# Attention block: q and k projections split and moved in the batch hand-over, double-buffered normalised input, value lag cut from 13 to 12

A Trainium2 kernel in raw Bass, reviewed for correctness before it was run.

## The reference

~~~python
import numpy as np
import jax
import jax.numpy as jnp
def _softmax(x, axis=-1):
    return jax.nn.softmax(x, axis=axis)
def _gelu(x):
    return jax.nn.gelu(x, approximate=True)
def _silu(x):
    return jax.nn.silu(x)
def _sigmoid(x):
    return jax.nn.sigmoid(x)
def _layernorm(x, axis=-1, eps=1e-05):
    m = jnp.mean(x, axis=axis, keepdims=True)
    v = jnp.var(x, axis=axis, keepdims=True)
    return (x - m) / jnp.sqrt(v + eps)
def _scatter_add(tgt, idx, src, axis=0):
    return tgt.at[idx].add(src)
def _segment_sum(src, seg, n):
    return jax.ops.segment_sum(src, seg, n)
kernel_name = 'mk_conv_seq_d1_conv_nchw256_r2_2ba782'
def setup_inputs(seed: int=0):
    np.random.seed(seed)
    _w = jnp.asarray
    def _rec_inputs():
        import jax
        import jax.numpy as jnp
        _gk = jax.random.key(seed)
        x = -0.0002928 + 1 * jax.random.normal(jax.random.fold_in(_gk, 1), (4, 128, 32, 32), jnp.float32)
        return x
    x = _rec_inputs()
    def _L0_conv_setup():
        import jax, jax.numpy as jnp
        import numpy as np
        GN_GROUPS = 8
        GN_EPS = 1e-05
        def _group_norm(x, w, b):
            B, C, H, W = x.shape
            g = x.reshape(B, GN_GROUPS, C // GN_GROUPS, H * W)
            mean = g.mean(axis=(2, 3), keepdims=True)
            var = g.var(axis=(2, 3), keepdims=True)
            g = (g - mean) * jax.lax.rsqrt(var + GN_EPS)
            h = g.reshape(B, C, H * W)
            return h * w[None, :, None] + b[None, :, None]
        key = jax.random.key(seed)
        ks = jax.random.split(key, 11)
        B, C, H, W = (4, 128, 32, 32)
        s = 1.0 / np.sqrt(C)
        inp = {'x': jax.random.normal(ks[0], (B, C, H, W), dtype=jnp.float32), 'gn_w': jnp.ones((C,), jnp.float32), 'gn_b': jnp.zeros((C,), jnp.float32), 'qw': jax.random.normal(ks[1], (C, C), jnp.float32) * s, 'qb': jnp.zeros((C,), jnp.float32), 'kw': jax.random.normal(ks[2], (C, C), jnp.float32) * s, 'kb': jnp.zeros((C,), jnp.float32), 'vw': jax.random.normal(ks[3], (C, C), jnp.float32) * s, 'vb': jnp.zeros((C,), jnp.float32), 'pw': jax.random.normal(ks[4], (C, C), jnp.float32) * s, 'pb': jnp.zeros((C,), jnp.float32)}
        return inp
    _L0_conv_all = _L0_conv_setup()
    _L0_conv_in = {k: v for k, v in _L0_conv_all.items() if k in ('gn_w', 'gn_b', 'qw', 'qb', 'kw', 'kb', 'vw', 'vb', 'pw', 'pb')}
    del _L0_conv_all
    return {'x': x, 'L0_conv_gn_w': _L0_conv_in['gn_w'], 'L0_conv_gn_b': _L0_conv_in['gn_b'], 'L0_conv_qw': _L0_conv_in['qw'], 'L0_conv_qb': _L0_conv_in['qb'], 'L0_conv_kw': _L0_conv_in['kw'], 'L0_conv_kb': _L0_conv_in['kb'], 'L0_conv_vw': _L0_conv_in['vw'], 'L0_conv_vb': _L0_conv_in['vb'], 'L0_conv_pw': _L0_conv_in['pw'], 'L0_conv_pb': _L0_conv_in['pb']}
def reference(x, L0_conv_gn_w, L0_conv_gn_b, L0_conv_qw, L0_conv_qb, L0_conv_kw, L0_conv_kb, L0_conv_vw, L0_conv_vb, L0_conv_pw, L0_conv_pb):
    import jax
    import jax.numpy as jnp
    def _L0_conv_ref(x, gn_w, gn_b, qw, qb, kw, kb, vw, vb, pw, pb):
        import jax, jax.numpy as jnp
        import numpy as np
        GN_GROUPS = 8
        GN_EPS = 1e-05
        def _group_norm(x, w, b):
            B, C, H, W = x.shape
            g = x.reshape(B, GN_GROUPS, C // GN_GROUPS, H * W)
            mean = g.mean(axis=(2, 3), keepdims=True)
            var = g.var(axis=(2, 3), keepdims=True)
            g = (g - mean) * jax.lax.rsqrt(var + GN_EPS)
            h = g.reshape(B, C, H * W)
            return h * w[None, :, None] + b[None, :, None]
        B, C, H, W = x.shape
        h = _group_norm(x, gn_w, gn_b)
        q = jnp.einsum('oc,bcn->bon', qw, h) + qb[None, :, None]
        k = jnp.einsum('oc,bcn->bon', kw, h) + kb[None, :, None]
        v = jnp.einsum('oc,bcn->bon', vw, h) + vb[None, :, None]
        attn = jnp.einsum('bcn,bcm->bnm', q, k) / jnp.sqrt(jnp.asarray(C, x.dtype))
        attn = jax.nn.softmax(attn, axis=-1)
        out = jnp.einsum('bnm,bcm->bcn', attn, v)
        out = jnp.einsum('oc,bcn->bon', pw, out) + pb[None, :, None]
        return x + out.reshape(B, C, H, W)
    def _gn(v, G=32, eps=1e-05):
        B_, C_, H_, W_ = v.shape
        g = v.reshape(B_, G, C_ // G, H_, W_)
        m = jnp.mean(g, axis=(2, 3, 4), keepdims=True)
        s = jnp.var(g, axis=(2, 3, 4), keepdims=True)
        return ((g - m) / jnp.sqrt(s + eps)).reshape(v.shape)
    def _ln_c(v, eps=1e-06):
        m = jnp.mean(v, axis=1, keepdims=True)
        s = jnp.var(v, axis=1, keepdims=True)
        return (v - m) / jnp.sqrt(s + eps)
    def _ln_t(v, eps=1e-05):
        m = jnp.mean(v, axis=-1, keepdims=True)
        s = jnp.var(v, axis=-1, keepdims=True)
        return (v - m) / jnp.sqrt(s + eps)
    def _to_tokens(v):
        B_, C_, H_, W_ = v.shape
        return v.reshape(B_, C_, H_ * W_).transpose(0, 2, 1)
    def _from_tokens(t, like):
        B_, C_, H_, W_ = like.shape
        return t.transpose(0, 2, 1).reshape(B_, C_, H_, W_)
    x = _L0_conv_ref(x, L0_conv_gn_w, L0_conv_gn_b, L0_conv_qw, L0_conv_qb, L0_conv_kw, L0_conv_kb, L0_conv_vw, L0_conv_vb, L0_conv_pw, L0_conv_pb)
    return x
_drawn_inputs = setup_inputs
def setup_inputs(seed=0):
    import zlib
    import numpy as np
    out = dict(_drawn_inputs(seed))
    spreads = {'L0_conv_gn_w': (1.0, 0.2),
     'L0_conv_gn_b': (0.0, 0.1),
     'L0_conv_qb': (0.0, 0.734),
     'L0_conv_kb': (0.0, 0.8),
     'L0_conv_vb': (0.0, 0.1),
     'L0_conv_pb': (0.0, 0.1)}
    factors = {}
    for name, (base, spread) in spreads.items():
        noise = np.random.default_rng([zlib.crc32(name.encode()), seed]).standard_normal(out[name].shape)
        drawn = base * np.exp(spread * noise) if base else spread * noise
        out[name] = jnp.asarray(drawn.astype(out[name].dtype))
    for name, factor in factors.items():
        out[name] = (out[name] * factor).astype(out[name].dtype)
    return out
~~~

## The kernel before

This version passed the check below.

~~~python
from contextlib import ExitStack
import concourse.bass as bass
from concourse import mybir
from concourse.alu_op_type import AluOpType as ALU
F32 = mybir.dt.float32
F32R = mybir.dt.float32r
ACT = mybir.ActivationFunctionType
AX = mybir.AxisListType
P = 128
Q = 32
NQ = P // Q
GROUPS = 8
EPS = 1e-5
BANK = 512
LAG = 13
AHEAD = 2
RING = 3
def build(nc, x, gn_w, gn_b, qw, qb, kw, kb, vw, vb, pw, pb, out):
    B, C, N = x.shape
    CH = N // P
    KT = CH
    CQ = CH * Q
    HALVES = N // BANK
    PT = KT // 2
    GC = BANK // P
    VP = 4
    VT = KT // VP
    SCALE = float(C) ** -0.5
    CPG = C // GROUPS
    STEPS = B * CH
    assert C == P and HALVES == 2 and 2 * NQ == CH and 2 * CQ == BANK and CQ * PT == N
    with ExitStack() as ctx:
        def sb(name, shape, dt=F32):
            return ctx.enter_context(nc.sbuf_tensor(name, shape, dt))
        def psum(name, shape):
            return ctx.enter_context(nc.psum_tensor(name, shape, F32))
        def sem(name):
            return ctx.enter_context(nc.semaphore(name))
        x_sb = sb("x_sb", [P, B, N])
        w_nat = sb("w_nat", [P, 4, P])
        rows = sb("rows", [6, P])
        cols = sb("cols", [P, 6])
        GNW, GNB, QB, KB, VB, PB = range(6)
        qb_scaled = sb("qb_scaled", [P, 1])
        out_bias = sb("out_bias", [P, 1])
        ident = sb("ident", [P, P])
        group_mean = sb("group_mean", [P, P])
        minus_half = sb("minus_half", [P, 1])
        warm = sb("warm", [P, 1])
        wqk_hi = sb("wqk_hi", [P, 2, P], F32R)
        wqk_lo = sb("wqk_lo", [P, 2, P], F32R)
        pwT = sb("pwT", [P, P])
        wpv = sb("wpv", [P, P])
        bn = sb("bn", [P, HALVES, 6])
        chan = sb("chan", [P, 2])
        gmean = sb("gmean", [P, 1])
        dmean = sb("dmean", [P, 1])
        cvar = sb("cvar", [P, 1])
        gvar = sb("gvar", [P, 1])
        rstd = sb("rstd", [P, 1])
        gscale = sb("gscale", [P, 1])
        gms = sb("gms", [P, 1])
        gshift = sb("gshift", [P, 1])
        h = sb("h", [P, N])
        h_hi = sb("h_hi", [P, N], F32R)
        h_lo = sb("h_lo", [P, N], F32R)
        qk_hi = sb("qk_hi", [P, 2, N], F32R)
        qk_lo = sb("qk_lo", [P, 2, N], F32R)
        v_hi = sb("v_hi", [P, 2, KT, P], F32R)
        v_lo = sb("v_lo", [P, 2, KT, P], F32R)
        negmax = sb("negmax", [P, CH])
        den = sb("den", [P, CH])
        rden = sb("rden", [P, 2, CH])
        probs = sb("probs", [P, 2, N])
        blocks = sb("blocks", [P, 2, NQ, KT, CH, Q])
        pT = sb("pT", [P, NQ, KT, CQ])
        p_hi = sb("p_hi", [P, RING, PT, CQ], F32R)
        p_lo = sb("p_lo", [P, RING, PT, CQ], F32R)
        rden_bc = sb("rden_bc", [P, N])
        normed = sb("normed", [P, 2, BANK])
        S = psum("S", [P, 2, N])
        ACC = psum("ACC", [P, NQ, CQ])
        BC = psum("BC", [P, BANK])
        VT_PS = psum("VT_PS", [P, BANK])
        w_psum = [S[:, n // 2, BANK * (n % 2):BANK * (n % 2) + P] for n in range(4)]
        x0_loaded, xs_loaded, w_loaded, rows_loaded = map(sem, ("x0_loaded", "xs_loaded", "w_loaded", "rows_loaded"))
        ident_ready, gm_ready, half_ready = map(sem, ("ident_ready", "gm_ready", "half_ready"))
        cols_psum, cols_ready, qbs_ready = map(sem, ("cols_psum", "cols_ready", "qbs_ready"))
        wT_psum, wqk_hi_ready, wqk_lo_ready = map(sem, ("wT_psum", "wqk_hi_ready", "wqk_lo_ready"))
        pwT_ready, wpv_psum, wpv_ready = map(sem, ("pwT_ready", "wpv_psum", "wpv_ready"))
        bias_psum, bias_ready = map(sem, ("bias_psum", "bias_ready"))
        bn_ready, chan_ready, gmean_psum, gmean_ready = map(sem, ("bn_ready", "chan_ready", "gmean_psum", "gmean_ready"))
        dmean_ready, cvar_ready, gvar_psum, gvar_ready = map(sem, ("dmean_ready", "cvar_ready", "gvar_psum", "gvar_ready"))
        rstd_ready, gscale_ready, gms_ready, gshift_ready = map(sem, ("rstd_ready", "gscale_ready", "gms_ready", "gshift_ready"))
        h_ready, h_hi_ready, h_lo_ready, resid_ready = map(sem, ("h_ready", "h_hi_ready", "h_lo_ready", "resid_ready"))
        qk_psum, qk_hi_ready, qk_lo_ready = map(sem, ("qk_psum", "qk_hi_ready", "qk_lo_ready"))
        v_psum, v_hi_ready, v_lo_ready = map(sem, ("v_psum", "v_hi_ready", "v_lo_ready"))
        scores_psum, negmax_ready, probs_ready, blocks_ready = map(sem, ("scores_psum", "negmax_ready", "probs_ready", "blocks_ready"))
        moved = [sem(f"moved{a}") for a in range(NQ)]
        MOVED = 16 * NQ
        p_hi_ready, p_lo_ready, part_done = map(sem, ("p_hi_ready", "p_lo_ready", "part_done"))
        rden_ready, bc_psum, bc_ready = map(sem, ("rden_ready", "bc_psum", "bc_ready"))
        normed_ready, out_ready, stored = map(sem, ("normed_ready", "out_ready", "stored"))
        block = ctx.enter_context(nc.Block())
        @block.sync
        def _(sp):
            sp.dma_start(x_sb[:, 0, :], x[0]).then_inc(x0_loaded, 16)
            for n, v in enumerate((gn_w, gn_b, qb, kb, vb, pb)):
                sp.dma_start(rows[n:n + 1, :], v.rearrange("(a c) -> a c", a=1)).then_inc(rows_loaded, 16)
            for n, w in enumerate((qw, kw, vw, pw)):
                sp.dma_start(w_nat[:, n, :], w).then_inc(w_loaded, 16)
            sp.dma_start(x_sb[:, 1:B, :], x[1:B].rearrange("b c n -> c b n")).then_inc(xs_loaded, 16)
            for b in range(B + 1):
                if b < B:
                    sp.wait_ge(blocks_ready, CH * (b + 1))
                    for a in range(NQ):
                        if b > 0:
                            sp.wait_ge(p_hi_ready, CH * (b - 1) + 2 * (a + 1))
                            sp.wait_ge(p_lo_ready, CH * (b - 1) + 2 * (a + 1))
                        for j in range(NQ):
                            sp.dma_start(pT[Q * j:Q * (j + 1), a].rearrange("p t n -> p (t n)"),
                                         blocks[Q * a:Q * (a + 1), b % 2, j].rearrange("p t c q -> p (t c q)"))\
                              .then_inc(moved[a], 16)
                if b > 0:
                    sp.wait_ge(out_ready, 2 * b)
                    sp.dma_start(out[b - 1], x_sb[:, b - 1, :]).then_inc(stored, 16)
            sp.wait_ge(stored, 16 * B)
        @block.tensor
        def _(pe):
            def group_means(b):
                pe.wait_ge(chan_ready, b + 1)
                pe.matmul(BC[:, 0:1], group_mean[:, :], chan[:, 0:1], start=True, stop=True).then_inc(gmean_psum, 1)
            def group_vars(b):
                pe.wait_ge(cvar_ready, b + 1)
                pe.matmul(BC[:, 2:3], group_mean[:, :], cvar[:, :], start=True, stop=True).then_inc(gvar_psum, 1)
            def project(b, w):
                if b > 0:
                    pe.wait_ge(probs_ready, CH * b - 1 + w)
                pe.wait_ge(h_hi_ready, b + 1)
                for f in range(HALVES):
                    cs = slice(BANK * f, BANK * (f + 1))
                    pe.matmul(S[:, w, cs], wqk_hi[:, w, :], h_hi[:, cs], start=True, stop=False)
                    pe.matmul(S[:, w, cs], wqk_lo[:, w, :], h_hi[:, cs], start=False, stop=False)
                pe.wait_ge(h_lo_ready, b + 1)
                for f in range(HALVES):
                    cs = slice(BANK * f, BANK * (f + 1))
                    last = pe.matmul(S[:, w, cs], wqk_hi[:, w, :], h_lo[:, cs], start=False, stop=True)
                last.then_inc(qk_psum, 1)
            def scores(c):
                b, i = c // CH, c % CH
                if i == 0:
                    pe.wait_ge(qk_hi_ready, 2 * (b + 1))
                    pe.wait_ge(qk_lo_ready, 2 * (b + 1))
                if c >= 2:
                    pe.wait_ge(probs_ready, c - 1)
                qs = slice(P * i, P * (i + 1))
                for f in range(HALVES):
                    ks = slice(BANK * f, BANK * (f + 1))
                    pe.matmul(S[:, c % 2, ks], qk_hi[:, 0, qs], qk_hi[:, 1, ks], start=True, stop=False)
                    pe.matmul(S[:, c % 2, ks], qk_hi[:, 0, qs], qk_lo[:, 1, ks], start=False, stop=False)
                for f in range(HALVES):
                    ks = slice(BANK * f, BANK * (f + 1))
                    last = pe.matmul(S[:, c % 2, ks], qk_lo[:, 0, qs], qk_hi[:, 1, ks], start=False, stop=True)
                last.then_inc(scores_psum, 1)
            def value_part(m):
                b, n = m // CH, m % CH
                a, half = n // 2, n % 2
                if n == 0:
                    pe.wait_ge(v_hi_ready, VP * (b + 1))
                    pe.wait_ge(v_lo_ready, VP * (b + 1))
                if n % 4 == 0 and b > 0:
                    pe.wait_ge(normed_ready, 2 * (b - 1) + n // 4 + 1)
                pe.wait_ge(p_hi_ready, m + 1)
                pe.wait_ge(p_lo_ready, m + 1)
                for u in range(PT):
                    t = PT * half + u
                    pe.matmul(ACC[:, a, :], v_hi[:, b % 2, t, :], p_hi[:, m % RING, u, :], start=(t == 0), stop=False)
                    pe.matmul(ACC[:, a, :], v_hi[:, b % 2, t, :], p_lo[:, m % RING, u, :], start=False, stop=False)
                    last = pe.matmul(ACC[:, a, :], v_lo[:, b % 2, t, :], p_hi[:, m % RING, u, :],
                                     start=False, stop=(t == KT - 1))
                last.then_inc(part_done, 1)
            def broadcast_rden(k):
                b, g = k // 2, k % 2
                pe.wait_ge(rden_ready, k + 1)
                if k > 0:
                    pe.wait_ge(bc_ready, k)
                pe.wait_ge(gvar_ready, min(b + 3, B))
                for c in range(GC):
                    col = rden[:, b % 2, GC * g + c:GC * g + c + 1]
                    last = pe.transpose(BC[:, P * c:P * (c + 1)], col.to_broadcast([P, P]), ident[:, :])
                last.then_inc(bc_psum, 1)
            def value_tiles(b, p):
                if b + p > 0:
                    pe.wait_ge(v_hi_ready, VP * b + p)
                    pe.wait_ge(v_lo_ready, VP * b + p)
                for u in range(VT):
                    t = VT * p + u
                    last = pe.matmul(VT_PS[:, P * u:P * (u + 1)], h[:, P * t:P * (t + 1)], wpv[:, :],
                                     start=True, stop=True)
                last.then_inc(v_psum, 1)
            pe.wait_ge(ident_ready, 1)
            pe.wait_ge(rows_loaded, 16 * 6)
            pe.transpose(VT_PS[:, 0:6], rows[:, :], ident[0:6, 0:6]).then_inc(cols_psum, 1)
            pe.wait_ge(w_loaded, 16 * 4)
            for n, w in enumerate((0, 1, 3)):
                pe.transpose(w_psum[n], w_nat[:, w, :], ident[:, :]).then_inc(wT_psum, 1)
            pe.wait_ge(gm_ready, 3)
            group_means(0)
            group_vars(0)
            pe.wait_ge(pwT_ready, 1)
            pe.matmul(w_psum[3], w_nat[:, 2, :], pwT[:, :], start=True, stop=True).then_inc(wpv_psum, 1)
            pe.wait_ge(cols_ready, 1)
            pe.wait_ge(gvar_ready, 1)
            pe.matmul(BC[:, 0:1], pwT[:, :], cols[:, VB:VB + 1], start=True, stop=True).then_inc(bias_psum, 1)
            pe.wait_ge(wqk_hi_ready, 2)
            pe.wait_ge(wqk_lo_ready, 2)
            pe.wait_ge(wpv_ready, 1)
            project(0, 0)
            project(0, 1)
            for c in range(STEPS + LAG):
                b, i = c // CH, c % CH
                if 0 < b < B and i == 0:
                    project(b, 1)
                if i == 0 and c >= LAG:
                    value_part(c - LAG)
                if c < STEPS:
                    scores(c)
                if i != 0 and c >= LAG:
                    value_part(c - LAG)
                if c >= CH and i in (LAG - CH + 1, LAG - CH + 2):
                    broadcast_rden(2 * (b - 1) + i - (LAG - CH + 1))
                if b < B - 1 and i == 0:
                    if b == 0:
                        pe.wait_ge(bias_ready, 1)
                    else:
                        pe.wait_ge(bc_ready, 2 * (b - 1))
                    group_means(b + 1)
                if b < B - 1 and i == 1:
                    group_vars(b + 1)
                if b < B and 2 <= i < 2 + VP:
                    value_tiles(b, i - 2)
                if b < B - 1 and i == CH - 1:
                    project(b + 1, 0)
        @block.scalar
        def _(act):
            def split_h(b):
                act.wait_ge(h_ready, b + 1)
                if b > 0:
                    act.wait_ge(qk_psum, 2 * b)
                act.copy(h_hi[:, :], h[:, :]).then_inc(h_hi_ready, 1)
            def add_qk_bias(b, w):
                act.wait_ge(qk_psum, 2 * b + w + 1)
                if b > 0:
                    act.wait_ge(scores_psum, CH * b)
                act.activation(qk_hi[:, w, :], S[:, w, :], ACT.Identity,
                               bias=(qb_scaled[:, :], cols[:, KB:KB + 1])[w]).then_inc(qk_hi_ready, 1)
            def exponentials(c):
                i = c % CH
                act.wait_ge(negmax_ready, c + 1)
                if c >= 2:
                    act.wait_ge(blocks_ready, c - 1)
                if c >= CH and i % GC == 0:
                    act.wait_ge(rden_ready, 2 * (c // CH - 1) + i // GC + 1)
                act.activation(probs[:, c % 2, :], S[:, c % 2, :], ACT.Exp, bias=negmax[:, i:i + 1],
                               accum_out=den[:, i:i + 1]).then_inc(probs_ready, 1)
            def split_probs(m):
                b, n = m // CH, m % CH
                a, half = n // 2, n % 2
                if half == 0:
                    act.wait_ge(moved[a], MOVED * (b + 1))
                if m >= RING:
                    act.wait_ge(part_done, m - RING + 1)
                    act.wait_ge(p_lo_ready, m - RING + 1)
                act.copy(p_hi[:, m % RING], pT[:, a, PT * half:PT * (half + 1), :]).then_inc(p_hi_ready, 1)
            def split_v(b, p):
                act.wait_ge(v_psum, VP * b + p + 1)
                if b > 1:
                    act.wait_ge(part_done, CH * (b - 1) - 1 + p // 2)
                act.copy(v_hi[:, b % 2, VT * p:VT * (p + 1), :],
                         VT_PS[:, 0:VT * P].rearrange("p (t c) -> p t c", t=VT)).then_inc(v_hi_ready, 1)
            act.wait_ge(half_ready, 1)
            act.activation(warm[:, :], minus_half[:, :], ACT.Exp)
            act.wait_ge(wT_psum, 1)
            act.mul(wqk_hi[:, 0, :], w_psum[0], SCALE).then_inc(wqk_hi_ready, 1)
            act.wait_ge(wT_psum, 2)
            act.copy(wqk_hi[:, 1, :], w_psum[1]).then_inc(wqk_hi_ready, 1)
            act.wait_ge(wT_psum, 3)
            act.copy(pwT[:, :], w_psum[2]).then_inc(pwT_ready, 1)
            split_h(0)
            act.wait_ge(qbs_ready, 1)
            add_qk_bias(0, 0)
            add_qk_bias(0, 1)
            for c in range(STEPS + LAG):
                b, i = c // CH, c % CH
                if 0 < b < B and i == 0:
                    add_qk_bias(b, 1)
                if 0 <= c + AHEAD - LAG < STEPS:
                    split_probs(c + AHEAD - LAG)
                if c < STEPS:
                    exponentials(c)
                if b < B and i == 1:
                    act.wait_ge(bias_ready, 1)
                    act.wait_ge(h_ready, b + 1)
                    act.activation(x_sb[:, b, :], x_sb[:, b, :], ACT.Identity, bias=out_bias[:, :])\
                       .then_inc(resid_ready, 1)
                if b < B and 2 <= i < 2 + VP:
                    split_v(b, i - 2)
                if c >= CH and i in (LAG - CH + 1, LAG - CH + 2):
                    g = i - (LAG - CH + 1)
                    act.wait_ge(bc_psum, 2 * (b - 1) + g + 1)
                    if b > 1:
                        act.wait_ge(normed_ready, 2 * (b - 1))
                    act.copy(rden_bc[:, BANK * g:BANK * (g + 1)], BC[:, :]).then_inc(bc_ready, 1)
                if b < B - 1 and i == CH - 2:
                    split_h(b + 1)
                if b < B - 1 and i == CH - 1:
                    add_qk_bias(b + 1, 0)
        @block.vector
        def _(dve):
            def channel_stats(b):
                for f in range(HALVES):
                    dve.bn_stats(bn[:, f, :], x_sb[:, b, BANK * f:BANK * (f + 1)]).then_inc(bn_ready, 1)
                dve.wait_ge(bn_ready, HALVES * (b + 1))
                if b > 0:
                    dve.wait_ge(gmean_psum, b)
                    dve.wait_ge(cvar_ready, b)
                dve.bn_aggr(chan[:, :], bn[:, :, :].rearrange("p a b -> p (a b)")).then_inc(chan_ready, 1)
            def channel_vars(b):
                dve.wait_ge(gmean_psum, b + 1)
                if b > 0:
                    dve.wait_ge(gms_ready, b)
                dve.tensor_copy(gmean[:, :], BC[:, 0:1]).then_inc(gmean_ready, 1)
                dve.wait_ge(gmean_ready, b + 1)
                dve.tensor_tensor(dmean[:, :], chan[:, 0:1], gmean[:, :], ALU.subtract).then_inc(dmean_ready, 1)
                dve.wait_ge(dmean_ready, b + 1)
                dve.scalar_tensor_tensor(cvar[:, :], dmean[:, :], dmean[:, 0:1], chan[:, 1:2], ALU.mult, ALU.add)\
                   .then_inc(cvar_ready, 1)
            def group_var(b):
                dve.wait_ge(gvar_psum, b + 1)
                dve.tensor_scalar(gvar[:, :], BC[:, 2:3], EPS, None, ALU.add).then_inc(gvar_ready, 1)
            def shift(b):
                dve.wait_ge(gscale_ready, b + 1)
                dve.tensor_tensor(gms[:, :], gmean[:, :], gscale[:, :], ALU.mult).then_inc(gms_ready, 1)
                dve.wait_ge(gms_ready, b + 1)
                dve.tensor_tensor(gshift[:, :], cols[:, GNB:GNB + 1], gms[:, :], ALU.subtract).then_inc(gshift_ready, 1)
            def normalize(b):
                dve.wait_ge(gshift_ready, b + 1)
                if b > 0:
                    dve.wait_ge(v_psum, VP * b)
                dve.tensor_scalar(h[:, :], x_sb[:, b, :], gscale[:, :], gshift[:, :], ALU.mult, ALU.add)\
                   .then_inc(h_ready, 1)
            def split_qk(b, w):
                dve.wait_ge(qk_hi_ready, 2 * b + w + 1)
                dve.scalar_tensor_tensor(qk_lo[:, w, :], S[:, w, :], (qb_scaled[:, :], cols[:, KB:KB + 1])[w],
                                         qk_hi[:, w, :].bitcast(F32), ALU.add, ALU.subtract).then_inc(qk_lo_ready, 1)
            def row_max(c):
                i = c % CH
                dve.wait_ge(scores_psum, c + 1)
                dve.tensor_reduce(negmax[:, i:i + 1], S[:, c % 2, :], AX.X, ALU.max, negate=True)\
                   .then_inc(negmax_ready, 1)
            def transpose_blocks(c):
                b, i = c // CH, c % CH
                dve.wait_ge(probs_ready, c + 1)
                if i == 0 and b > 1:
                    for a in range(NQ):
                        dve.wait_ge(moved[a], MOVED * (b - 1))
                dve.transpose(blocks[:, b % 2, :, :, i, :].rearrange("p j t q -> p t j q"),
                              probs[:, c % 2, :].rearrange("p (t j q) -> p t j q", t=KT, j=NQ)).then_inc(blocks_ready, 1)
                if i % GC == GC - 1:
                    g = i // GC
                    if b > 1:
                        dve.wait_ge(bc_psum, 2 * (b - 2) + g + 1)
                    dve.reciprocal(rden[:, b % 2, GC * g:GC * (g + 1)], den[:, GC * g:GC * (g + 1)])\
                       .then_inc(rden_ready, 1)
            def divide(b, half):
                dve.wait_ge(part_done, CH * b + 4 * (half + 1))
                dve.wait_ge(bc_ready, 2 * (b + 1))
                if b > 0:
                    dve.wait_ge(out_ready, 2 * (b - 1) + half + 1)
                a = slice(2 * half, 2 * half + 2)
                dve.tensor_tensor(normed[:, half, :].rearrange("p (c a q) -> p c a q", c=CH, a=2),
                                  ACC[:, a, :].rearrange("p a (c q) -> p c a q", c=CH),
                                  rden_bc[:, :].rearrange("p (c a q) -> p c a q", c=CH, a=NQ)[:, :, a, :], ALU.mult)\
                   .then_inc(normed_ready, 1)
            def split_v(b, p):
                dve.wait_ge(v_hi_ready, VP * b + p + 1)
                ts = slice(VT * p, VT * (p + 1))
                dve.tensor_tensor(v_lo[:, b % 2, ts, :], VT_PS[:, 0:VT * P].rearrange("p (t c) -> p t c", t=VT),
                                  v_hi[:, b % 2, ts, :].bitcast(F32), ALU.subtract).then_inc(v_lo_ready, 1)
            dve.memset(minus_half[:, :], -0.5).then_inc(half_ready, 1)
            dve.wait_ge(x0_loaded, 16)
            channel_stats(0)
            dve.wait_ge(cols_psum, 1)
            dve.tensor_copy(cols[:, :], VT_PS[:, 0:6]).then_inc(cols_ready, 1)
            dve.wait_ge(cols_ready, 1)
            dve.tensor_scalar(qb_scaled[:, :], cols[:, QB:QB + 1], SCALE, None, ALU.mult).then_inc(qbs_ready, 1)
            channel_vars(0)
            group_var(0)
            for w, scale in ((0, SCALE), (1, 1.0)):
                dve.wait_ge(wqk_hi_ready, w + 1)
                dve.scalar_tensor_tensor(wqk_lo[:, w, :], w_psum[w], scale, wqk_hi[:, w, :].bitcast(F32),
                                         ALU.mult, ALU.subtract).then_inc(wqk_lo_ready, 1)
            shift(0)
            normalize(0)
            dve.wait_ge(wpv_psum, 1)
            dve.tensor_copy(wpv[:, :], w_psum[3]).then_inc(wpv_ready, 1)
            dve.wait_ge(bias_psum, 1)
            dve.tensor_tensor(out_bias[:, :], BC[:, 0:1], cols[:, PB:PB + 1], ALU.add).then_inc(bias_ready, 1)
            split_qk(0, 0)
            split_qk(0, 1)
            dve.wait_ge(xs_loaded, 16)
            for c in range(STEPS + LAG + 1):
                b, i = c // CH, c % CH
                if 0 < b < B and i == 0:
                    split_qk(b, 1)
                if c < STEPS:
                    row_max(c)
                if 0 < c <= STEPS:
                    transpose_blocks(c - 1)
                if c >= LAG + 4 and (c - LAG) % 4 == 0:
                    m = c - LAG - 4
                    divide(m // CH, m % CH // 4)
                if b < B - 1 and i == 0:
                    channel_stats(b + 1)
                if b < B - 1 and i == 1:
                    channel_vars(b + 1)
                if b < B - 1 and i == 2:
                    group_var(b + 1)
                if b < B and 2 <= i < 2 + VP:
                    split_v(b, i - 2)
                if b < B - 1 and i == 4:
                    shift(b + 1)
                if b < B - 1 and i == CH - 2:
                    normalize(b + 1)
                if b < B - 1 and i == CH - 1:
                    split_qk(b + 1, 0)
        @block.gpsimd
        def _(pool):
            def group_scale(b):
                pool.wait_ge(gvar_ready, b + 1)
                if b > 0:
                    pool.wait_ge(h_ready, b)
                pool.tensor_tensor(rstd[:, :], gvar[:, :], minus_half[:, :], ALU.pow).then_inc(rstd_ready, 1)
                pool.wait_ge(rstd_ready, b + 1)
                pool.tensor_tensor(gscale[:, :], rstd[:, :], cols[:, GNW:GNW + 1], ALU.mult).then_inc(gscale_ready, 1)
            def split_h(b):
                pool.wait_ge(h_hi_ready, b + 1)
                pool.tensor_tensor(h_lo[:, :], h[:, :], h_hi[:, :].bitcast(F32), ALU.subtract).then_inc(h_lo_ready, 1)
            def split_probs(m):
                n = m % CH
                a, half = n // 2, n % 2
                pool.wait_ge(p_hi_ready, m + 1)
                pool.tensor_tensor(p_lo[:, m % RING], pT[:, a, PT * half:PT * (half + 1), :],
                                   p_hi[:, m % RING].bitcast(F32), ALU.subtract).then_inc(p_lo_ready, 1)
            def add_residual(b, half):
                pool.wait_ge(normed_ready, 2 * b + half + 1)
                pool.wait_ge(resid_ready, b + 1)
                xs = x_sb[:, b, :].rearrange("p (c h r) -> p c h r", c=CH, h=2)[:, :, half, :]
                pool.tensor_tensor(xs, normed[:, half, :].rearrange("p (c r) -> p c r", c=CH), xs, ALU.add)\
                    .then_inc(out_ready, 1)
            pool.memset(ident[:, :], 0.0).then_inc(gm_ready, 1)
            pool.wait_ge(gm_ready, 1)
            pool.affine_select(out=ident[:, :], in_=ident[:, :], compare_op=ALU.not_equal, fill=1.0, base=0,
                               pattern=[[-1, P]], channel_multiplier=1).then_inc(ident_ready, 1)
            gm = group_mean[:, :].rearrange("p (g c) -> p g c", g=GROUPS)
            pool.memset(group_mean[:, :], 1.0 / CPG).then_inc(gm_ready, 1)
            pool.wait_ge(gm_ready, 2)
            pool.affine_select(out=gm, in_=gm, compare_op=ALU.is_ge, fill=0.0, base=0,
                               pattern=[[-CPG, GROUPS], [0, CPG]], channel_multiplier=1).then_inc(ident_ready, 1)
            pool.wait_ge(ident_ready, 2)
            pool.affine_select(out=gm, in_=gm, compare_op=ALU.is_ge, fill=0.0, base=CPG - 1,
                               pattern=[[CPG, GROUPS], [0, CPG]], channel_multiplier=-1).then_inc(gm_ready, 1)
            pool.wait_ge(half_ready, 1)
            pool.wait_ge(cols_ready, 1)
            group_scale(0)
            split_h(0)
            for c in range(STEPS + LAG + 1):
                b, i = c // CH, c % CH
                if 0 <= c + AHEAD - LAG < STEPS:
                    split_probs(c + AHEAD - LAG)
                if b < B - 1 and i == 2:
                    group_scale(b + 1)
                if b < B - 1 and i == CH - 2:
                    split_h(b + 1)
                if c >= LAG + 4 and (c - LAG) % 4 == 0:
                    m = c - LAG - 4
                    add_residual(m // CH, m % CH // 4)
def kernel(x, L0_conv_gn_w, L0_conv_gn_b, L0_conv_qw, L0_conv_qb, L0_conv_kw, L0_conv_kb,
           L0_conv_vw, L0_conv_vb, L0_conv_pw, L0_conv_pb):
    import numpy as np
    import concourse.bacc as bacc
    from concourse.bass_utils import run_bass_kernel_spmd
    B, C, H, W = x.shape
    given = {
        "x": np.asarray(x).reshape(B, C, H * W),
        "gn_w": L0_conv_gn_w, "gn_b": L0_conv_gn_b, "qw": L0_conv_qw, "qb": L0_conv_qb,
        "kw": L0_conv_kw, "kb": L0_conv_kb, "vw": L0_conv_vw, "vb": L0_conv_vb,
        "pw": L0_conv_pw, "pb": L0_conv_pb,
    }
    arrays = {name: np.ascontiguousarray(a) for name, a in given.items()}
    nc = bacc.Bacc("TRN2", target_bir_lowering=False, num_devices=1)
    ins = {n: nc.dram_tensor(n, a.shape, mybir.dt.from_np(a.dtype), kind="ExternalInput").ap()
           for n, a in arrays.items()}
    out = nc.dram_tensor("out", arrays["x"].shape, F32, kind="ExternalOutput").ap()
    build(nc, **ins, out=out)
    got = run_bass_kernel_spmd(nc, [arrays], core_ids=[0])
    return got.results[0]["out"].reshape(B, C, H, W)
~~~

## The change

The change shortens the bubble at each batch boundary. The k projection of the next batch now runs into score slot 0 right after the last score tile is issued, and the q projection follows into slot 1 in two bank-sized halves, so that bias add, hi/lo split and first score tile can overlap. Group statistics are spread over more steps, and normalisation moves forward to step 5 into a second `h` buffer. The value products trail the scores by 12 steps instead of 13.

~~~diff
--- before.py
+++ after.py
@@ -11,10 +11,11 @@
 NQ = P // Q
 GROUPS = 8
 EPS = 1e-5
 BANK = 512
-LAG = 13
+LAG = 12
 AHEAD = 2
+V_STEP = LAG - 10
 RING = 3
 def build(nc, x, gn_w, gn_b, qw, qb, kw, kb, vw, vb, pw, pb, out):
     B, C, N = x.shape
     CH = N // P
@@ -60,9 +61,9 @@
         rstd = sb("rstd", [P, 1])
         gscale = sb("gscale", [P, 1])
         gms = sb("gms", [P, 1])
         gshift = sb("gshift", [P, 1])
-        h = sb("h", [P, N])
+        h = sb("h", [P, 2, N])
         h_hi = sb("h_hi", [P, N], F32R)
         h_lo = sb("h_lo", [P, N], F32R)
         qk_hi = sb("qk_hi", [P, 2, N], F32R)
         qk_lo = sb("qk_lo", [P, 2, N], F32R)
@@ -92,9 +93,10 @@
         bn_ready, chan_ready, gmean_psum, gmean_ready = map(sem, ("bn_ready", "chan_ready", "gmean_psum", "gmean_ready"))
         dmean_ready, cvar_ready, gvar_psum, gvar_ready = map(sem, ("dmean_ready", "cvar_ready", "gvar_psum", "gvar_ready"))
         rstd_ready, gscale_ready, gms_ready, gshift_ready = map(sem, ("rstd_ready", "gscale_ready", "gms_ready", "gshift_ready"))
         h_ready, h_hi_ready, h_lo_ready, resid_ready = map(sem, ("h_ready", "h_hi_ready", "h_lo_ready", "resid_ready"))
-        qk_psum, qk_hi_ready, qk_lo_ready = map(sem, ("qk_psum", "qk_hi_ready", "qk_lo_ready"))
+        k_psum, k_hi_ready, k_lo_ready = map(sem, ("k_psum", "k_hi_ready", "k_lo_ready"))
+        q_psum, q_hi_ready, q_lo_ready = map(sem, ("q_psum", "q_hi_ready", "q_lo_ready"))
         v_psum, v_hi_ready, v_lo_ready = map(sem, ("v_psum", "v_hi_ready", "v_lo_ready"))
         scores_psum, negmax_ready, probs_ready, blocks_ready = map(sem, ("scores_psum", "negmax_ready", "probs_ready", "blocks_ready"))
         moved = [sem(f"moved{a}") for a in range(NQ)]
         MOVED = 16 * NQ
@@ -132,26 +134,39 @@
                 pe.matmul(BC[:, 0:1], group_mean[:, :], chan[:, 0:1], start=True, stop=True).then_inc(gmean_psum, 1)
             def group_vars(b):
                 pe.wait_ge(cvar_ready, b + 1)
                 pe.matmul(BC[:, 2:3], group_mean[:, :], cvar[:, :], start=True, stop=True).then_inc(gvar_psum, 1)
-            def project(b, w):
-                if b > 0:
-                    pe.wait_ge(probs_ready, CH * b - 1 + w)
+            def project_k(b):
+                if b > 0:
+                    pe.wait_ge(probs_ready, CH * b - 1)
                 pe.wait_ge(h_hi_ready, b + 1)
                 for f in range(HALVES):
                     cs = slice(BANK * f, BANK * (f + 1))
-                    pe.matmul(S[:, w, cs], wqk_hi[:, w, :], h_hi[:, cs], start=True, stop=False)
-                    pe.matmul(S[:, w, cs], wqk_lo[:, w, :], h_hi[:, cs], start=False, stop=False)
+                    pe.matmul(S[:, 0, cs], wqk_hi[:, 1, :], h_hi[:, cs], start=True, stop=False)
+                    pe.matmul(S[:, 0, cs], wqk_lo[:, 1, :], h_hi[:, cs], start=False, stop=False)
                 pe.wait_ge(h_lo_ready, b + 1)
                 for f in range(HALVES):
                     cs = slice(BANK * f, BANK * (f + 1))
-                    last = pe.matmul(S[:, w, cs], wqk_hi[:, w, :], h_lo[:, cs], start=False, stop=True)
-                last.then_inc(qk_psum, 1)
+                    last = pe.matmul(S[:, 0, cs], wqk_hi[:, 1, :], h_lo[:, cs], start=False, stop=True)
+                last.then_inc(k_psum, 1)
+            def project_q(b):
+                if b > 0:
+                    pe.wait_ge(probs_ready, CH * b)
+                for f in range(HALVES):
+                    cs = slice(BANK * f, BANK * (f + 1))
+                    pe.matmul(S[:, 1, cs], wqk_lo[:, 0, :], h_hi[:, cs], start=True, stop=False)
+                    pe.matmul(S[:, 1, cs], wqk_hi[:, 0, :], h_hi[:, cs], start=False, stop=False)
+                    pe.matmul(S[:, 1, cs], wqk_hi[:, 0, :], h_lo[:, cs], start=False, stop=True).then_inc(q_psum, 1)
             def scores(c):
                 b, i = c // CH, c % CH
                 if i == 0:
-                    pe.wait_ge(qk_hi_ready, 2 * (b + 1))
-                    pe.wait_ge(qk_lo_ready, 2 * (b + 1))
+                    pe.wait_ge(k_hi_ready, b + 1)
+                    pe.wait_ge(k_lo_ready, b + 1)
+                    pe.wait_ge(q_hi_ready, 2 * b + 1)
+                    pe.wait_ge(q_lo_ready, 2 * b + 1)
+                if i == 1:
+                    pe.wait_ge(q_hi_ready, 2 * (b + 1))
+                    pe.wait_ge(q_lo_ready, 2 * (b + 1))
                 if c >= 2:
                     pe.wait_ge(probs_ready, c - 1)
                 qs = slice(P * i, P * (i + 1))
                 for f in range(HALVES):
@@ -194,9 +209,9 @@
                     pe.wait_ge(v_hi_ready, VP * b + p)
                     pe.wait_ge(v_lo_ready, VP * b + p)
                 for u in range(VT):
                     t = VT * p + u
-                    last = pe.matmul(VT_PS[:, P * u:P * (u + 1)], h[:, P * t:P * (t + 1)], wpv[:, :],
+                    last = pe.matmul(VT_PS[:, P * u:P * (u + 1)], h[:, b % 2, P * t:P * (t + 1)], wpv[:, :],
                                      start=True, stop=True)
                 last.then_inc(v_psum, 1)
             pe.wait_ge(ident_ready, 1)
             pe.wait_ge(rows_loaded, 16 * 6)
@@ -214,47 +229,51 @@
             pe.matmul(BC[:, 0:1], pwT[:, :], cols[:, VB:VB + 1], start=True, stop=True).then_inc(bias_psum, 1)
             pe.wait_ge(wqk_hi_ready, 2)
             pe.wait_ge(wqk_lo_ready, 2)
             pe.wait_ge(wpv_ready, 1)
-            project(0, 0)
-            project(0, 1)
+            project_k(0)
+            project_q(0)
             for c in range(STEPS + LAG):
                 b, i = c // CH, c % CH
                 if 0 < b < B and i == 0:
-                    project(b, 1)
+                    project_q(b)
                 if i == 0 and c >= LAG:
                     value_part(c - LAG)
                 if c < STEPS:
                     scores(c)
+                if b < B - 1 and i == CH - 1:
+                    project_k(b + 1)
                 if i != 0 and c >= LAG:
                     value_part(c - LAG)
                 if c >= CH and i in (LAG - CH + 1, LAG - CH + 2):
                     broadcast_rden(2 * (b - 1) + i - (LAG - CH + 1))
-                if b < B - 1 and i == 0:
+                if b < B - 1 and i == 1:
                     if b == 0:
                         pe.wait_ge(bias_ready, 1)
                     else:
                         pe.wait_ge(bc_ready, 2 * (b - 1))
                     group_means(b + 1)
-                if b < B - 1 and i == 1:
+                if b < B - 1 and i == 3:
                     group_vars(b + 1)
-                if b < B and 2 <= i < 2 + VP:
-                    value_tiles(b, i - 2)
-                if b < B - 1 and i == CH - 1:
-                    project(b + 1, 0)
+                if b < B and 0 <= i - V_STEP < VP:
+                    value_tiles(b, i - V_STEP)
         @block.scalar
         def _(act):
             def split_h(b):
                 act.wait_ge(h_ready, b + 1)
                 if b > 0:
-                    act.wait_ge(qk_psum, 2 * b)
-                act.copy(h_hi[:, :], h[:, :]).then_inc(h_hi_ready, 1)
-            def add_qk_bias(b, w):
-                act.wait_ge(qk_psum, 2 * b + w + 1)
+                    act.wait_ge(q_psum, 2 * b)
+                act.copy(h_hi[:, :], h[:, b % 2, :]).then_inc(h_hi_ready, 1)
+            def add_k_bias(b):
+                act.wait_ge(k_psum, b + 1)
                 if b > 0:
                     act.wait_ge(scores_psum, CH * b)
-                act.activation(qk_hi[:, w, :], S[:, w, :], ACT.Identity,
-                               bias=(qb_scaled[:, :], cols[:, KB:KB + 1])[w]).then_inc(qk_hi_ready, 1)
+                act.activation(qk_hi[:, 1, :], S[:, 0, :], ACT.Identity, bias=cols[:, KB:KB + 1]).then_inc(k_hi_ready, 1)
+            def add_q_bias(b):
+                for f in range(HALVES):
+                    act.wait_ge(q_psum, 2 * b + f + 1)
+                    cs = slice(BANK * f, BANK * (f + 1))
+                    act.activation(qk_hi[:, 0, cs], S[:, 1, cs], ACT.Identity, bias=qb_scaled[:, :]).then_inc(q_hi_ready, 1)
             def exponentials(c):
                 i = c % CH
                 act.wait_ge(negmax_ready, c + 1)
                 if c >= 2:
@@ -287,14 +306,15 @@
             act.wait_ge(wT_psum, 3)
             act.copy(pwT[:, :], w_psum[2]).then_inc(pwT_ready, 1)
             split_h(0)
             act.wait_ge(qbs_ready, 1)
-            add_qk_bias(0, 0)
-            add_qk_bias(0, 1)
+            add_k_bias(0)
+            add_q_bias(0)
             for c in range(STEPS + LAG):
                 b, i = c // CH, c % CH
                 if 0 < b < B and i == 0:
-                    add_qk_bias(b, 1)
+                    add_k_bias(b)
+                    add_q_bias(b)
                 if 0 <= c + AHEAD - LAG < STEPS:
                     split_probs(c + AHEAD - LAG)
                 if c < STEPS:
                     exponentials(c)
@@ -302,20 +322,18 @@
                     act.wait_ge(bias_ready, 1)
                     act.wait_ge(h_ready, b + 1)
                     act.activation(x_sb[:, b, :], x_sb[:, b, :], ACT.Identity, bias=out_bias[:, :])\
                        .then_inc(resid_ready, 1)
-                if b < B and 2 <= i < 2 + VP:
-                    split_v(b, i - 2)
+                if b < B and 0 <= i - V_STEP < VP:
+                    split_v(b, i - V_STEP)
                 if c >= CH and i in (LAG - CH + 1, LAG - CH + 2):
                     g = i - (LAG - CH + 1)
                     act.wait_ge(bc_psum, 2 * (b - 1) + g + 1)
                     if b > 1:
                         act.wait_ge(normed_ready, 2 * (b - 1))
                     act.copy(rden_bc[:, BANK * g:BANK * (g + 1)], BC[:, :]).then_inc(bc_ready, 1)
                 if b < B - 1 and i == CH - 2:
                     split_h(b + 1)
-                if b < B - 1 and i == CH - 1:
-                    add_qk_bias(b + 1, 0)
         @block.vector
         def _(dve):
             def channel_stats(b):
                 for f in range(HALVES):
@@ -346,14 +364,20 @@
             def normalize(b):
                 dve.wait_ge(gshift_ready, b + 1)
                 if b > 0:
                     dve.wait_ge(v_psum, VP * b)
-                dve.tensor_scalar(h[:, :], x_sb[:, b, :], gscale[:, :], gshift[:, :], ALU.mult, ALU.add)\
+                dve.tensor_scalar(h[:, b % 2, :], x_sb[:, b, :], gscale[:, :], gshift[:, :], ALU.mult, ALU.add)\
                    .then_inc(h_ready, 1)
-            def split_qk(b, w):
-                dve.wait_ge(qk_hi_ready, 2 * b + w + 1)
-                dve.scalar_tensor_tensor(qk_lo[:, w, :], S[:, w, :], (qb_scaled[:, :], cols[:, KB:KB + 1])[w],
-                                         qk_hi[:, w, :].bitcast(F32), ALU.add, ALU.subtract).then_inc(qk_lo_ready, 1)
+            def split_k(b):
+                dve.wait_ge(k_hi_ready, b + 1)
+                dve.scalar_tensor_tensor(qk_lo[:, 1, :], S[:, 0, :], cols[:, KB:KB + 1], qk_hi[:, 1, :].bitcast(F32),
+                                         ALU.add, ALU.subtract).then_inc(k_lo_ready, 1)
+            def split_q(b):
+                for f in range(HALVES):
+                    dve.wait_ge(q_hi_ready, 2 * b + f + 1)
+                    cs = slice(BANK * f, BANK * (f + 1))
+                    dve.scalar_tensor_tensor(qk_lo[:, 0, cs], S[:, 1, cs], qb_scaled[:, :], qk_hi[:, 0, cs].bitcast(F32),
+                                             ALU.add, ALU.subtract).then_inc(q_lo_ready, 1)
             def row_max(c):
                 i = c % CH
                 dve.wait_ge(scores_psum, c + 1)
                 dve.tensor_reduce(negmax[:, i:i + 1], S[:, c % 2, :], AX.X, ALU.max, negate=True)\
@@ -405,36 +429,36 @@
             dve.wait_ge(wpv_psum, 1)
             dve.tensor_copy(wpv[:, :], w_psum[3]).then_inc(wpv_ready, 1)
             dve.wait_ge(bias_psum, 1)
             dve.tensor_tensor(out_bias[:, :], BC[:, 0:1], cols[:, PB:PB + 1], ALU.add).then_inc(bias_ready, 1)
-            split_qk(0, 0)
-            split_qk(0, 1)
+            split_k(0)
+            split_q(0)
             dve.wait_ge(xs_loaded, 16)
             for c in range(STEPS + LAG + 1):
                 b, i = c // CH, c % CH
+                if c > 0 and i == 0 and b <= B:
+                    transpose_blocks(c - 1)
                 if 0 < b < B and i == 0:
-                    split_qk(b, 1)
+                    split_k(b)
+                    split_q(b)
                 if c < STEPS:
                     row_max(c)
-                if 0 < c <= STEPS:
+                if i > 0 and c < STEPS:
                     transpose_blocks(c - 1)
                 if c >= LAG + 4 and (c - LAG) % 4 == 0:
                     m = c - LAG - 4
                     divide(m // CH, m % CH // 4)
                 if b < B - 1 and i == 0:
                     channel_stats(b + 1)
-                if b < B - 1 and i == 1:
+                if b < B - 1 and i == 2:
                     channel_vars(b + 1)
-                if b < B - 1 and i == 2:
+                if b < B - 1 and i == 4:
                     group_var(b + 1)
-                if b < B and 2 <= i < 2 + VP:
-                    split_v(b, i - 2)
-                if b < B - 1 and i == 4:
+                if b < B and 0 <= i - V_STEP < VP:
+                    split_v(b, i - V_STEP)
+                if b < B - 1 and i == 5:
                     shift(b + 1)
-                if b < B - 1 and i == CH - 2:
                     normalize(b + 1)
-                if b < B - 1 and i == CH - 1:
-                    split_qk(b + 1, 0)
         @block.gpsimd
         def _(pool):
             def group_scale(b):
                 pool.wait_ge(gvar_ready, b + 1)
@@ -444,9 +468,9 @@
                 pool.wait_ge(rstd_ready, b + 1)
                 pool.tensor_tensor(gscale[:, :], rstd[:, :], cols[:, GNW:GNW + 1], ALU.mult).then_inc(gscale_ready, 1)
             def split_h(b):
                 pool.wait_ge(h_hi_ready, b + 1)
-                pool.tensor_tensor(h_lo[:, :], h[:, :], h_hi[:, :].bitcast(F32), ALU.subtract).then_inc(h_lo_ready, 1)
+                pool.tensor_tensor(h_lo[:, :], h[:, b % 2, :], h_hi[:, :].bitcast(F32), ALU.subtract).then_inc(h_lo_ready, 1)
             def split_probs(m):
                 n = m % CH
                 a, half = n // 2, n % 2
                 pool.wait_ge(p_hi_ready, m + 1)
@@ -477,9 +501,9 @@
             for c in range(STEPS + LAG + 1):
                 b, i = c // CH, c % CH
                 if 0 <= c + AHEAD - LAG < STEPS:
                     split_probs(c + AHEAD - LAG)
-                if b < B - 1 and i == 2:
+                if b < B - 1 and i == 4:
                     group_scale(b + 1)
                 if b < B - 1 and i == CH - 2:
                     split_h(b + 1)
                 if c >= LAG + 4 and (c - LAG) % 4 == 0:
~~~

## The check

The check is the build for the chip, then a run in the instruction-level simulator with its race detector on. The run must end, and the outputs must be finite and agree with the reference within bounds. The ways it can end:

A. it passes
B. a data race: two accesses to the same memory (SBUF, PSUM or DRAM) that nothing orders, a PSUM bank conflict among them
C. a semaphore race: a wait that different increments can meet, or an increment or clear that is not ordered with a wait and can change what the wait sees
D. deadlock or hang: instructions wait on each other for ever, whether the build finds the cycle, the simulator stops, or the run times out
E. NaN or inf turns up in an output or on the way
F. wrong values: finite, but they differ from the reference by more than the check allows
G. a read of memory that was never written or still holds another tile's data, or an access out of bounds
H. the build refuses the kernel: no space, an operand or instruction that the hardware rules do not allow, or a check of the builder such as low-precision accumulation
I. the chip stops the program with an error

## The review, before the run

Constants: B=4, CH=8, STEPS=32, LAG=12, V_STEP=2, RING=3. Steps are c = 8b+i.

**Score banks at the hand-over.** `S` holds slot 0 in banks 0–1 and slot 1 in banks 2–3.
- `project_k(b+1)` at i=7 waits `probs_ready >= CH*(b+1)-1`. Exp and row max of the last even tile are therefore done, while tile c sits in slot 1.
- `project_q(b)` waits `probs_ready >= CH*b`, so slot 1 is free.
- The first `q_psum` increment frees bank 2 while PE fills bank 3. ACT follows by half, and DVE follows ACT through `q_hi_ready`, so no two engines share a bank.
- `scores(8b)` overwrites slot 0 after `k_hi_ready` and `k_lo_ready` reach b+1. It reads only q columns 0–127, inside the first half, covered by `2 * b + 1`.
- `scores(8b+1)` overwrites slot 1 after both q counters reach 2(b+1). Safe.

**qk_hi and qk_lo reuse.** `add_k_bias` waits `scores_psum >= CH*b`. `add_q_bias` follows it on ACT, and DVE follows both through the hi counters. Weight index 1 goes with KB, and index 0 with `qb_scaled`. Safe.

**h, h_hi, h_lo.**
- `normalize(n)` writes `h[:, n % 2]` after `v_psum >= 4n`. PE's `project_k(n-1)` had already waited for `h_hi_ready` and `h_lo_ready`, so the ACT and Pool readers of batch n-2 are finished.
- `split_h(n)` waits `q_psum >= 2n`, which matches two increments per batch.
- `project_q` needs no h wait, because `project_k` on the same queue took both.

**BC bank.** Mean matmul at i=1, DVE copy at i=2, variance matmul at i=3, DVE read at i=4, broadcasts at i=5 and 6. The broadcasts wait `gvar_ready >= min(b+3, B)`, and the next means wait `bc_ready >= 2(b-1)`. At b=1 that wait is zero, but `chan_ready >= 3` comes after DVE's `group_var(1)`. Safe.

**Value path.**
- `value_part(m)` runs at c=m+12 and `split_probs(m)` at c=m+10. Their ring wait asks for `value_part(m-3)` at PE step m+9. No cycle.
- `split_v(b,0)` at 8b+2 needs part 8b-10, which PE issues in that step before `value_tiles`. `split_v(b,2)` needs a part from 8b+3.
- Divides fall at c=16, 20, …, 44, and the DVE and Pool loops run to 44. Broadcasts end at 37 and 38. Parts 0–31 run at 12–43.
- ACT's `normed_ready >= 2(b-1)` at 8b+5 is met by the divide at 8b+4.

**Transposes.** Steps 8, 16, 24 and 32 cover tiles 7, 15, 23 and 31; steps with i>0 below 32 cover the rest. That makes 32 in order, so the `blocks_ready` counts hold. At i=0 DVE transposes before `split_k`, and this needs only exp(c-1).

**Liveness of the earlier chain.** DVE at i=5 waits for Pool's scale at i=4, which needs `group_var` at DVE i=4 and `p_hi` from ACT's i=4. `project_k` at PE i=7 needs ACT and Pool `split_h` at i=6, and neither needs the `value_part` now behind it. ACT at i=0 waits for `k_psum` and `q_psum`; `project_q` needs only exps already issued. SP's moves for `split_probs(8b)` at ACT 8b+10 need `blocks_ready` 8(b+1), met at DVE 8b+8. No cycle.

**Statistics scratch.** `gscale` is rewritten after `h_ready >= b`; `gmean` after `gms_ready`; `gshift` is waited before normalisation.

**Numerics.** The three q terms are only reordered; every operand keeps its dtype.

**Space, the place of least trust.** The large SBUF tensors sum to 211,456 bytes per partition, `h` now 8,192 and `blocks` 65,536. Eighteen small tensors add about 640 at 32-byte padding, giving about 212,100. The Trainium skill's SBUF page leaves about 208 KiB (212,992) after the descriptor scratch. It fits with under 1 KiB spare; coarser padding or hidden constants could break it. PSUM uses 4+2+1+1 = 8 banks.

Chances: A 83, B 4, C 1, D 3, E 0.5, F 2, G 0.5, H 5.5, I 0.5.

Forecast: A

## The result

The version passed the check.

## Why

The run ended with no race reported and with outputs inside the bounds. No earlier attempt or partial run of this version is shown, so the account below comes from counting the code. None of the slips named here was run.

**Score slot 0.** `project_k(b+1)` stands after `scores(c)` at i=7, with c=8b+7. It waits `probs_ready >= CH*b - 1` with its own b, which is 8b+7 here. That means exponentials 0 to 8b+6 are done, including the last even tile. Tile 8b+7 is still live, but in slot 1. Aiming k at slot 1 under that same wait could have overwritten that tile before its exponential had read it.

**Score slot 1.** `project_q` fills bank 2, increments `q_psum`, then fills bank 3. ACT and DVE follow one half at a time. `scores(8b)` reads only q columns 0 to 127, so `2 * b + 1` is enough for it. `scores(8b+1)` overwrites both banks, and its `probs_ready` wait of 8b is already met (at c=1 the code skips it). Only `pe.wait_ge(q_hi_ready, 2 * (b + 1))` and the matching `q_lo_ready` wait hold it back. Without the `if i == 1` block, PE could have written bank 3 while ACT or DVE was still reading it.

**Counter units.** `q_psum`, `q_hi_ready` and `q_lo_ready` rise by two per batch, and the k counters by one. `act.wait_ge(q_psum, 2 * b)` in `split_h` matches that. With a single increment per batch ACT would have stopped even earlier, for ever, at the second-half wait of `add_q_bias(0)`, which asks for 2.

**Statistics schedule.** Means run on PE at i=1, the mean copy on DVE at i=2, variances on PE at i=3, the variance read on DVE at i=4, and the broadcast on PE at i=5. Each of these stands one step after the one before it; Pool's `group_scale`, at i=4, shares its step with the variance read. Suppose `group_vars` had stayed at i=1. In PE order it stands before `scores(8b+2)`. In DVE order `channel_vars` at i=2 stands after `row_max(8b+2)`. PE would wait for `cvar_ready`, DVE would wait for the score tile behind that wait, and both would stop.

**Lag of 12.** `split_v(b, 0)` waits for part 8b-10 when b > 1. PE issues that part in step 8b+2, ahead of `value_tiles`. The divide that ACT needs at 8b+5 falls at 8b+4. The DVE and Pool loops reach c=44, the last divide and the last residual add.

**Split transposes.** The branch with `b <= B` takes tiles 7, 15, 23 and 31, and the other branch takes the rest, which makes 32. With `b < B`, tile 31 would be lost, `blocks_ready` would stop at 31 and SP would wait for 32 for ever.

**The h buffer.** `normalize(n)` still waits `v_psum >= VP * n`, so PE has finished reading batch n-1. PE had already taken `h_hi_ready` and `h_lo_ready` for that batch before its value tiles. That wait alone orders the rewrite, so the second half of `h` is not what keeps it safe.

**Space.** The large tensors come to 211,456 bytes per partition, and the small ones to about 640. The build accepted this. The allocator's actual limit and padding are not shown, so the real margin is unknown.

**Not settled.** No timing is shown, so whether the batch boundary became shorter is open. The size of the numerical margin is not shown either.

## On a chip

The pass gives no time on a chip, so the intended gain at the batch boundary is unmeasured; nothing shown bears on it. The PSUM page of the Trainium skill says two engines in one bank and quadrant at once raise an error and corrupt data, and in the score banks the semaphores counted above keep them apart. How closely the simulator's fp32r products and GpSimd `pow` match the chip's rounding is not shown.

## The review in hindsight

The forecast was right. What decided it was treating the hand-over as two slots and four banks and setting each wait against the tile it frees: `CH*(b+1)-1` for slot 0, `CH*b` for slot 1, then the half counters for the first two score tiles. Counting the steps of the statistics chain and of the value path closed the deadlock question.

The SBUF sum was also worth doing. It singled out a point that the code alone could not settle, and the build settled it.

One small gap: the review lists the `v_psum` wait and the two-slot `h` together as safe. It does not say that the wait alone already orders the rewrite. That matters because the added 4 KiB is what makes the space tight.

## What to carry to other kernels

When a schedule shifts work between steps of in-order engine queues, list for each wait the step of its producer and whatever that producer must itself get past first. When one counter becomes two, or one operation becomes two halves, recount every wait on it in the new units, and check the first overwrite of the whole buffer against the last half. When a buffer is doubled, add up the partition bytes and see whether an existing wait already orders the reuse.
